# A change to a kernel

A Trainium2 kernel in raw Bass. Each change is traced through the code before it is run; then its result is given, and at the end why.

## The inputs

The reference program's inputs, by name, type and shape:

~~~text
x: float32 [32, 128, 128]
ctx_1024: float32 [32, 128, 128]
mask_BxSxS2_if1: int32 [32, 128, 128]
g_xattn: float32 [2]
g_ffn: float32 [2]
L0_xattn_Wg: float32 [128, 8]
L0_xattn_bg: float32 [8]
L0_xattn_W1: float32 [8, 128, 512]
L0_xattn_b1: float32 [8, 512]
L0_xattn_W2: float32 [8, 512, 128]
L0_xattn_b2: float32 [8, 128]
L0_ffn_router_w: float32 [128, 4]
L0_ffn_router_b: float32 [4]
L0_ffn_w1: float32 [4, 128, 512]
L0_ffn_w3: float32 [4, 128, 512]
L0_ffn_w2: float32 [4, 512, 128]
L1_xattn_Wq: float32 [128, 128]
L1_xattn_bq: float32 [128]
L1_xattn_Wk: float32 [128, 128]
L1_xattn_bk: float32 [128]
L1_xattn_Wv: float32 [128, 128]
L1_xattn_bv: float32 [128]
L1_xattn_Wo: float32 [128, 128]
L1_xattn_bo: float32 [128]
L1_ffn_w_gate: float32 [352, 128]
L1_ffn_w_up: float32 [352, 128]
L1_ffn_w_down: float32 [128, 352]
~~~

## The kernel

This version passes the check below. Parts that the changes do not touch are left out, as marked.

~~~python
import concourse.bass as bass
from concourse import mybir
from contextlib import ExitStack
fp32 = mybir.dt.float32
fp32r = mybir.dt.float32r
int32 = mybir.dt.int32
uint32 = mybir.dt.uint32
ALU = mybir.AluOpType
ACT = mybir.ActivationFunctionType
AX = mybir.AxisListType
P = 128
B, S, D = 32, 128, 128
TG = 4
NT = TG * S
NG = B // TG
NPAIR = B // 2
E0, E1, F = 8, 4, 512
FC = F // P
K0 = 2
N1 = E1 * FC
NTILE = (K0 * B * S + E0 * (NT - 1)) // NT
SLOTS = NTILE * NT
CAPT = B * S // NT
NCH = NTILE * FC
WT = 4 * F
H, DK = 16, 8
HB = 4
STK = 3 * DK
VW = DK + 1
I1 = 352
BLK = 16
LN_EPS = 1e-5
BIG = 3.0e38
MASKED = -2.0 ** 100
C_ROUND = 1.5 * 2.0 ** 22
NUDGE = 1.0 - 2.0 ** -22
LAG0 = 3
NM = 4
GROUP = 96.0
PE_AT = {"xnT": -22.71, "logits": -16.05, "up": -1.24, "down": 6.44, "cbc": 12.83, "back": 103.94, "nxT": 110.9,
         "q": 111.78, "s": 118.2, "pt": 122.48, "pv": 126.08, "onT": 144.82, "wo": 146.63, "f_xt": 181.33,
         "f_g": 184.32, "f_u": 184.68, "f_ht": 202.83, "f_dn": 210}
ACT_AT = {"xnT": -21.52, "logits": -8.93, "tanh": -0.24, "hi": 4.82, "cbc": 13.22, "nxT": 109.82, "q": 110.57,
          "exp": 120.17, "pt": 124.92, "onT": 145.21, "f_xt": 184.23, "f_g": 185.55, "f_ht": 203.96}
DVE_AT = {"mix": -37.37, "ln": -30.97, "lnx": -24.4, "xnT": -18.39, "logits": -12.72, "places": -8.44, "gated": 1.52,
          "swiglu": 3.35, "combine": 28.32, "last": 100.85, "back": 107.18, "a_ln": 107.28, "a_lnx": 108.79,
          "mask": 110.34, "q": 110.39, "max": 120.46, "o": 145.67, "wo": 149.61, "f_ln": 173.87, "f_x0": 177.59,
          "f_x2": 179.55, "f_gu": 187.21, "f_h0": 192.03, "f_h2": 196.04, "f_dn": 214.9}
POOL_AT = {"gather": -81.52, "ln": -28.71, "logits": 3.52, "lo": 4.92, "acc": 31.22, "resid": 103.86, "a_ln": 105.86,
           "f_ln": 170.25, "f_x1": 179.75, "f_x3": 184.72, "f_h1": 192.91, "f_h3": 198.01}
SP_AT = {"x": -80, "m": 86.36, "k": 107.78, "v": 117.84, "q_out": 118.22, "q_in": 134.97, "store": 233.34}
EACH = {"row": ("onT", "wo", "f_g", "f_u", "f_ht", "mask", "o", "f_gu", "v", "m"),
        "pair": ("f_xt", "f_dn", "f_ln", "f_x0", "f_x1", "f_x2", "f_x3", "f_h0", "f_h1", "f_h2", "f_h3", "store"),
        "chunk": ("up", "down", "tanh", "hi", "gated", "swiglu", "lo"),
        "expert": ("cbc", "combine", "acc"),
        "quad": ("s", "pt", "pv", "exp", "max")}
ROW_LATER = {"f_g": (0, 1.6), "f_u": (0, 1.6), "f_ht": (0, 1.2), "f_gu": (0, 2.4)}
QUAD = GROUP / 16
M_STEPS = {"s", "pt", "onT", "wo", "f_xt", "f_g", "f_u", "f_ht", "f_dn", "cbc", "xnT", "logits", "back", "nxT", "q"}
def in_order(table):
    timed = []
    for what, t in table.items():
        kind = next((k for k, names in EACH.items() if what in names), "group")
        if kind == "group":
            timed += [(t + GROUP * g, what, g) for g in range(NG)]
        elif kind == "chunk":
            timed += [(t + GROUP / N1 * q, what, q) for q in range(NG * N1)]
        elif kind == "expert":
            timed += [(t + GROUP / E1 * e, what, e) for e in range(NG * E1)]
        elif kind == "quad":
            timed += [(t + QUAD * u, what, u) for u in range(B * HB)]
        elif kind == "pair":
            timed += [(t + GROUP / 2 * p, what, p) for p in range(NPAIR)]
        elif what in ROW_LATER:
            timed += [(t + GROUP / 2 * (b // 2) + ROW_LATER[what][b % 2], what, b) for b in range(B)]
        else:
            timed += [(t + GROUP / TG * b, what, b) for b in range(B)]
    return [(what, i) for _, what, i in sorted(timed, key=lambda e: e[0])]
def numbered(order, steps):
    return {step: n for n, step in enumerate(s for s in order if s[0] in steps)}
def flamingo_kernel(nc, x, ctx, mask, g_xattn, g_ffn, Wg, bg, W1, b1, W2, b2, rw, rb, w1, w3, w2,
                    Wq, bq, Wk, bk, Wv, bv, Wo, bo, w_gate, w_up, w_down, out):
    ex = ExitStack()
    with ex:
        def sb(name, shape, dt=fp32):
            return ex.enter_context(nc.sbuf_tensor(name, shape, dt))
        def ps(name):
            return ex.enter_context(nc.psum_tensor(name, [P, NT], fp32))
        def sem(name):
            return ex.enter_context(nc.semaphore(name))
        def dram(name, shape):
            return nc.dram_tensor(name, shape, fp32, kind="Internal").ap()
        w_dram, b_dram = dram("w_dram", (E0, P, WT)), dram("b_dram", (E0, P, 8))
        xs_dram, ys_dram = dram("xs_dram", (SLOTS, D)), dram("ys_dram", (SLOTS, D))
        k_dram, q_dram = dram("k_dram", (NG, 2, HB, DK, HB * NT)), dram("q_dram", (NG, 2, HB, DK, HB * NT))
        v_dram = dram("v_dram", (B, P, H * VW))
        w1_hi, w1_lo = sb("w1_hi", [P, E1, F], fp32r), sb("w1_lo", [P, E1, F], fp32r)
        w3_hi, w3_lo = sb("w3_hi", [P, E1, F], fp32r), sb("w3_lo", [P, E1, F], fp32r)
        w2_hi, w2_lo = sb("w2_hi", [P, E1, F], fp32r), sb("w2_lo", [P, E1, F], fp32r)
        rw_sb, rw_hi, rw_lo = sb("rw_sb", [P, E1]), sb("rw_hi", [P, E1], fp32r), sb("rw_lo", [P, E1], fp32r)
        Wg_sb = sb("Wg_sb", [P, E0])
        bg_bc, rb_bc = sb("bg_bc", [P, E0]), sb("rb_bc", [P, E1])
        biasB = sb("biasB", [P, E0, 8])
        WqT, WkT, WvT, WoT = (sb(n, [P, P]) for n in ("WqT", "WkT", "WvT", "WoT"))
        qk_rows, qk_turn = sb("qk_rows", [1, 2, P]), sb("qk_turn", [1, 2, P])
        qk_bias, bv_col = sb("qk_bias", [P, 2]), sb("bv_col", [P, 1])
        bo_bc, tgbo = sb("bo_bc", [P, P]), sb("tgbo", [P, P])
        wgT, wuT, wdT = sb("wgT", [P, I1]), sb("wuT", [P, I1]), sb("wdT", [P, 3, P])
        ident, ident_r = sb("ident", [P, P]), sb("ident_r", [P, P], fp32r)
# ... lines 110 to 112 left out
        with nc.sbuf_tensor("xall", [P, B, D], fp32) as xall:
# ... lines 114 to 116 left out
        with nc.sbuf_tensor("ctxT", [P, NG, NT], fp32) as ctx_turned_in:
# ... lines 118 to 121 left out
        before, all_ones = sb("before", [P, P], fp32r), sb("all_ones", [P, P], fp32r)
# ... lines 123 to 146 left out
        cbc = [sb(f"cbc{i}", [P, NT]) for i in range(2)]
        acc, part = sb("acc", [P, NT]), sb("part", [P, NT])
        N_BIAS = E0 * FC + E0
# ... lines 150 to 158 left out
        nxT = sb("nxT", [P, NT])
        q_hi, q_lo = sb("q_hi", [P, NT], fp32r), sb("q_lo", [P, NT], fp32r)
        qst = [w[:, :].rearrange("p (i t) -> p i t", i=HB) for w in wt[0:2]]
        kst = [v.rearrange("p (i t) -> p i t", i=HB) for v in (key_stack[:, :], wt[2][:, :])]
        vst = [sb(f"vst{i}", [P, H, VW]) for i in range(2)]
        mask_sb = [sb(f"mask_sb{i}", [P, S], int32) for i in range(2)]
        mneg = [sb(f"mneg{i}", [P, S], fp32r) for i in range(2)]
        nmax = [sb(f"nmax{i}", [P, HB]) for i in range(4)]
        pr = [sb(f"pr{i}", [P, NT]) for i in range(2)]
        pT = [sb(f"pT{i}", [P, NT]) for i in range(2)]
        rinv, On, OT = sb("rinv", [P, H]), sb("On", [P, H, DK]), sb("OT", [P, P])
        bn2, mv2, ve2, rstd2 = sb("bn2", [P, 2, 6]), sb("mv2", [P, 2, 2]), sb("ve2", [P, 2]), sb("rstd2", [P, 2])
        xnf, xqT = (late[:, 2 * P * i:2 * P * (i + 1)].rearrange("p (j d) -> p j d", j=2) for i in range(2))
        sg, hh = [late[:, 4 * P + I1 * i:4 * P + I1 * (i + 1)] for i in range(2)], sb("hh", [P, 2, I1])
        hqT = sb("hqT", [P, 2, 3, P])
        room = {}
# ... lines 175 to 177 left out
        def quantising(kind, t):
            rows, n = t.shape[0], t.shape[1]
            nb = n // BLK
            v, m, amax, scale, rcp = (a[0:rows, 0:w] for a, w in zip(room[kind], (n, n, nb, nb, nb)))
            tb, vb = (a.rearrange("p (b k) -> p b k", k=BLK) for a in (t, v))
            return tb, vb, v, m, amax, scale, rcp, *(a.unsqueeze(2).broadcast_to([rows, nb, BLK]) for a in (scale, rcp))
        x_all, h_all = xnf[:, :, :].rearrange("p j d -> p (j d)"), hh[:, :, :].rearrange("p j d -> p (j d)")
        ctx_in = [a[:, :, :].rearrange("p j d -> p (j d)") for a in (xmid, nxn, xatt, nat)]
        ctx_in += [h32[0][:, :], h32[1][:, :], h32[2][:, :], part[:, :]]
        ctxT = [ctx_turned_in[:, g, :] for g in range(NG)]
        stage = [pr[0], pr[1], pT[0], pT[1]]
        k_hi, k_lo = [xn_hi[1], xn_lo[1]], [q_hi, q_lo]
        vsg = [a[:, 0:TG * H * VW].rearrange("p (j h w) -> p j h w", j=TG, h=H) for a in
               (h_all, hqT[:, :, :, :].rearrange("p a w n -> p (a w n)"))]
        attw_nat, zeros = xr[0][:, :, :], xr[1][:, :, :].rearrange("p j d -> p (j d)")
        gate_nat = nxT[:, 0:3 * P].rearrange("p (w n) -> p w n", w=3)
        up_nat, down_nat = yg[:, 0:2, :, :].rearrange("p j c d -> p (j c) d")[:, 0:3, :], yg[:, 2:4, :, :].rearrange("p j c d -> p (j c d)")[:, 0:I1]
# ... lines 195 to 198 left out
        U = [ps(f"U{i}") for i in range(2)]
        Y, OA = ps("Y"), ps("OA")
        Y0 = [Y, OA]
        O_v = OA[:, 0:H * VW].rearrange("p (h w) -> p h w", w=VW)
        M = [ps(f"M{i}") for i in range(NM)]
        zeros_made, ident_made, consts_made = sem("zeros_made"), sem("ident_made"), sem("consts_made")
        router_loaded, small_loaded, bias_loaded, attw_loaded, mlp_loaded = (sem(n) for n in ("router_loaded", "small_loaded", "bias_loaded", "attw_loaded", "mlp_loaded"))
# ... lines 206 to 216 left out
        k_full, v_full, k_hi_made, k_lo_made, v_made = (sem(n) for n in ("k_full", "v_full", "k_hi_made", "k_lo_made", "v_made"))
        k_stored, v_stored = [sem(f"k_stored{i}") for i in range(2)], [sem(f"v_stored{i}") for i in range(2)]
# ... lines 219 to 232 left out
        m_full, m_emptied = sem("m_full"), [sem(f"m_emptied{i}") for i in range(NM)]
        stats1, ve1_made, rstd1_done, ln1_done = sem("stats1"), sem("ve1_made"), sem("rstd1_done"), sem("ln1_done")
        xr_made, q_hi_done, q_lo_done, q_stored = sem("xr_made"), sem("q_hi_done"), sem("q_lo_done"), sem("q_stored")
        q_loaded, k_loaded = [sem(f"q_loaded{i}") for i in range(2)], [sem(f"k_loaded{i}") for i in range(2)]
        v_loaded, mask_loaded = [sem(f"v_loaded{i}") for i in range(2)], [sem(f"mask_loaded{i}") for i in range(2)]
        mask_made, nmax_done, pv_done, rinv_made, o_emptied = sem("mask_made"), sem("nmax_done"), sem("pv_done"), sem("rinv_made"), sem("o_emptied")
        stats2, ve2_made, rstd2_done = sem("stats2"), sem("ve2_made"), sem("rstd2_done")
        sg_made, hh_made = sem("sg_made"), sem("hh_made")
        scales_made, products_made, steps_made, pool_rounding, quantised = (
            {k: sem(f"{n}_{k}") for k in ("x", "h")} for n in ("scales_made", "products_made", "steps_made", "pool_rounding", "quantised"))
# ... lines 243 to 245 left out
        def row_bc(v, n):
            return v.rearrange("(a n) -> a n", a=1).broadcast_to([P, n])
# ... lines 248 to 256 left out
        NP = len(pieces)
        pe_order, act_order, dve_order, pool_order, sp_order = (in_order(t) for t in (PE_AT, ACT_AT, DVE_AT, POOL_AT, SP_AT))
        m_at = numbered(pe_order, M_STEPS)
        def m_bank(step):
            k = m_at[step]
            return M[k % NM], m_emptied[k % NM], k // NM
        def m_given_back(step):
            _, emptied, earlier = m_bank(step)
            return emptied, earlier + 1
        def tile_chunks():
            for n in range(NCH + 2 * FC):
                yield n, n // FC, n % FC
        block = ex.enter_context(nc.Block())
        @block.sync
        def _(sp):
            def load_piece(k):
                if k >= 4:
                    sp.wait_ge(wsplit, k - 3)
                dst, src = stage[k % 4][:, :], pieces[k][0]
                if len(src.shape) == 3:
                    dst = dst.rearrange("p (c n) -> p c n", c=FC)
                sp.dma_start(dst, src).then_inc(staged[k % 4], 16)
# ... lines 279 to 307 left out
            def keys_out(g):
                sp.wait_ge(k_lo_made, g + 1)
                rows = k_dram[g].rearrange("t j d (i n) -> t (j d i) n", i=HB)
                for t, src in ((0, k_hi), (1, k_lo)):
                    sp.dma_start(rows[t], src[g % 2][:, :].bitcast(fp32)).then_inc(k_stored[g % 2], 16)
                sp.wait_ge(v_made, g + 1)
                sp.dma_start(v_dram[g * TG:(g + 1) * TG].rearrange("j p c -> p j c"), vsg[g % 2].rearrange("p j h w -> p j (h w)")).then_inc(v_stored[g % 2], 16)
            for e in range(E0):
                sp.wait_ge(wsplit, 2 * e + 2)
                sp.dma_start(w_dram[e], wt[e % 3][:, :].bitcast(fp32)).then_inc(w_stored[e % 3], 16)
# ... lines 318 to 327 left out
            def tile_weights(i):
                if i == 0:
                    sp.wait_ge(owners_made, 1)
                    for k in range(3):
                        sp.wait_ge(w_stored[k], 16 * ((E0 + 2 - k) // 3))
                    sp.wait_ge(bias_stored, 16)
                if i >= 3:
                    sp.wait_ge(yT_made, i - 2)
                e = sp.value_load(owni[0:1, i:i + 1], min_val=0, max_val=E0 - 1)
                sp.dma_start(wt[i % 3][:, :].bitcast(fp32), w_dram[bass.ds(e, 1)].rearrange("a p n -> p (a n)")).then_inc(wt_loaded[i % 3], 16)
                sp.dma_start(bt[i % 3][:, :], b_dram[bass.ds(e, 1)].rearrange("a p n -> p (a n)")).then_inc(wt_loaded[i % 3], 16)
            def tile_inputs(i):
                if i >= 3:
                    sp.wait_ge(xs_turned, i - 2)
                sp.dma_start(xs[i % 3][:, :, :], xs_dram[i * NT:(i + 1) * NT, :].rearrange("(p j) d -> p j d", p=P)).then_inc(xs_loaded[i % 3], 16)
            def tile_result(i):
                sp.wait_ge(yn_made, i + 1)
                sp.dma_start(ys_dram[i * NT:(i + 1) * NT, :].rearrange("(p j) d -> p j d", p=P),
                             yn[i % 2][:, :].rearrange("p (j d) -> p j d", d=D)).then_inc(y_stored[i % 2], 16)
# ... lines 347 to 362 left out
            tile_result(NTILE - 2)
            tile_result(NTILE - 1)
            def values(b):
                sp.dma_start(vst[b % 2][:, :, :], v_dram[b].rearrange("p (h w) -> p h w", w=VW)).then_inc(v_loaded[b % 2], 16)
            def masks(b):
                sp.dma_start(mask_sb[b % 2][:, :], mask[b]).then_inc(mask_loaded[b % 2], 16)
            def stacked(dst, src, g, parts, loaded):
                for t, part in enumerate(parts):
                    for j in range(HB):
                        sp.dma_start(dst[g % 2][32 * j + DK * t:32 * j + DK * (t + 1), :, :].rearrange("p i n -> p (i n)").bitcast(fp32),
                                     src[g, part, j]).then_inc(loaded[g % 2], 16)
            for k in range(2):
                sp.wait_ge(k_stored[k], 16 * 2 * NG // 2)
                sp.wait_ge(v_stored[k], 16 * NG // 2)
            for g in range(2):
                stacked(kst, k_dram, g, (0, 1, 0), k_loaded)
                values(g)
                masks(g)
            for what, i in sp_order:
                if what == "x" and i >= 2:
                    sp.wait_ge(*m_given_back(("back", i - 2)))
                    sp.dma_start(xin[i % 2][:, :, :], x_v[i]).then_inc(x_loaded[i % 2], 16)
                elif what == "k" and i >= 2:
                    sp.wait_ge(m_full, m_at["s", (i - 1) * TG * HB - 1] + 1)
                    stacked(kst, k_dram, i, (0, 1, 0), k_loaded)
                elif what == "q_out":
# ... lines 389 to 398 left out
                elif what == "v" and i >= 2:
                    sp.wait_ge(pv_done, HB * (i - 1))
                    values(i)
                elif what == "m" and i >= 2:
                    sp.wait_ge(mask_made, i - 1)
                    masks(i)
                elif what == "store":
                    sp.wait_ge(*m_given_back(("f_dn", i)))
                    sp.dma_start(out[2 * i:2 * i + 2].rearrange("j s d -> s j d"), xatt[:, 2 * (i % 2):2 * (i % 2) + 2, :]).then_inc(xatt_free[i % 2], 16)
            for j in range(2):
                sp.wait_ge(xatt_free[j], 32 + 16 * (NPAIR // 2))
        @block.gpsimd
        def _(pool):
            nc.gpsimd.memset(ident[:, :], 0.0).then_inc(zeros_made, 1)
            nc.gpsimd.memset(minus_half[:, :], -0.5).then_inc(zeros_made, 1)
            nc.gpsimd.memset(lower[:, :, :], 1.0).then_inc(zeros_made, 1)
            nc.gpsimd.memset(eqA[:, 0:P // E0, :], 1.0).then_inc(zeros_made, 1)
            pool.wait_ge(zeros_made, 4)
            nc.gpsimd.affine_select(out=ident[:, :], in_=ident[:, :], compare_op=ALU.not_equal, fill=1.0, base=0,
                                    pattern=[[-1, P]], channel_multiplier=1).then_inc(ident_made, 1)
            nc.gpsimd.affine_select(out=lower[:, :, :], in_=lower[:, :, :], compare_op=ALU.is_gt, fill=0.0, base=0,
# ... lines 420 to 424 left out
            pool.wait_ge(ident_made, 4)
            nc.gpsimd.tensor_scalar(ident_r[:, :], ident[:, :], 1.0, 0.0, ALU.mult, ALU.add).then_inc(ident_made, 1)
            pool.wait_ge(statsA, 1)
            nc.gpsimd.tensor_scalar_add(veA[:, :], mvA[:, :, 1], LN_EPS).then_inc(veA_made, 1)
# ... lines 429 to 448 left out
            def quantise(kind, part, t, n):
                tb, vb, v, m, _, _, _, scale, rcp = quantising(kind, t)
                if part == 1:
                    pool.wait_ge(scales_made[kind], n + 1)
                    nc.gpsimd.tensor_tensor(vb, tb, rcp, ALU.mult).then_inc(products_made[kind], 1)
                else:
                    pool.wait_ge(steps_made[kind], n + 1)
                    nc.gpsimd.tensor_tensor(v, v, m, ALU.add).then_inc(pool_rounding[kind], 1)
                    pool.wait_ge(pool_rounding[kind], 2 * n + 1)
                    nc.gpsimd.tensor_tensor(v, v, m, ALU.subtract).then_inc(pool_rounding[kind], 1)
                    pool.wait_ge(pool_rounding[kind], 2 * n + 2)
                    nc.gpsimd.tensor_tensor(tb, vb, scale, ALU.mult).then_inc(quantised[kind], 1)
# ... lines 461 to 517 left out
        def _(act):
# ... lines 519 to 548 left out
            nc.scalar.activation(tg[:, 2:4], g_raw[:, 2:4], ACT.Copy, scale=0.5)
            nc.scalar.activation(rw_hi[:, :], rw_sb[:, :], ACT.Copy).then_inc(gains_made, 1)
            def split_hi(k):
                act.wait_ge(staged[k % 4], 16 * (k // 4 + 1))
                if 6 <= k < 2 * E0 and k % 2 == 0:
                    act.wait_ge(w_stored[k // 2 % 3], 16 * (k // 6))
                nc.scalar.activation(pieces[k][1], stage[k % 4][:, :], ACT.Copy).then_inc(wsplit_hi, 1)
            def keys_values(g):
                act.wait_ge(k_full, g + 1)
                if g >= 2:
                    act.wait_ge(k_stored[g % 2], 16 * 2 * (g // 2))
                nc.scalar.activation(k_hi[g % 2][:, :], M[g % 2][:, :], ACT.Identity, bias=qk_bias[:, 1:2]).then_inc(k_hi_made, 1)
                act.wait_ge(v_full, g + 1)
                if g >= 2:
                    act.wait_ge(v_stored[g % 2], 16 * (g // 2))
                nc.scalar.activation(vsg[g % 2][:, :, :, 0:DK], M[2 + g % 2][:, :].rearrange("p (j h d) -> p j h d", j=TG, h=H), ACT.Copy).then_inc(v_made, 1)
            for k in range(4):
                split_hi(k)
            for g in range(2):
# ... lines 568 to 574 left out
            act.wait_ge(mlp_turned, 1)
            nc.scalar.activation(wgT[:, :], U[1][:, 0:I1], ACT.Copy).then_inc(mlp_made, 1)
            act.wait_ge(mlp_turned, 2)
            nc.scalar.activation(wuT[:, :], OA[:, 0:I1], ACT.Copy).then_inc(mlp_made, 1)
            act.wait_ge(mlp_turned, 3)
            nc.scalar.activation(wdT[:, 0:2, :], Y[:, 0:2 * P].rearrange("p (c n) -> p c n", n=P), ACT.Copy)
            nc.scalar.activation(wdT[0:I1 - 2 * P, 2, :], Y[0:I1 - 2 * P, 2 * P:3 * P], ACT.Copy).then_inc(mlp_made, 1)
            def xs_hi(i):
                act.wait_ge(xs_turned, i + 1)
                if i >= 2:
                    act.wait_ge(up0_done, FC * (i - 1))
                if i == 1:
                    for k in range(2):
                        act.wait_ge(k_stored[k], 16 * 2 * NG // 2)
                nc.scalar.activation(xn_hi[i % 2][:, :], M[i % 2][:, :], ACT.Copy).then_inc(xshi_done, 1)
# ... lines 590 to 605 left out
            for what, i in act_order:
# ... lines 607 to 631 left out
                elif what == "nxT":
                    if i >= 1:
                        act.wait_ge(m_full, m_at["q", i - 1] + 1)
                    nc.scalar.activation(nxT[:, :], bank[:, :], ACT.Copy).then_inc(emptied, 1)
                elif what == "q":
                    if i >= 1:
                        act.wait_ge(q_stored, 16 * 2 * i)
                    nc.scalar.activation(q_hi[:, :], bank[:, :], ACT.Identity, bias=qk_bias[:, 0:1]).then_inc(q_hi_done, 1)
                elif what == "exp":
                    act.wait_ge(nmax_done, i + 1)
                    bank, emptied, _ = m_bank(("s", i))
                    if i >= 2:
                        act.wait_ge(m_full, m_at["pt", i - 2] + 1)
                    for r in range(HB):
                        c = slice(r * S, (r + 1) * S)
                        done = nc.scalar.activation(pr[i % 2][:, c], bank[:, c], ACT.Exp, bias=nmax[i % 4][:, r:r + 1])
                    done.then_inc(emptied, 1)
                elif what == "pt":
                    if i >= 2:
                        act.wait_ge(pv_done, i - 1)
                    nc.scalar.activation(pT[i % 2][:, :], bank[:, :], ACT.Copy).then_inc(emptied, 1)
                elif what == "onT":
                    if i >= 1:
                        act.wait_ge(m_full, m_at["wo", i - 1] + 1)
                    nc.scalar.activation(OT[:, :], bank[:, 0:P], ACT.Copy).then_inc(emptied, 1)
                elif what == "f_xt":
                    if i >= 1:
                        act.wait_ge(m_full, m_at["f_u", 2 * i - 1] + 1)
                    nc.scalar.activation(xqT[:, :, :], bank[:, 0:2 * P].rearrange("p (j n) -> p j n", j=2), ACT.Copy).then_inc(emptied, 1)
                elif what == "f_g":
                    if i >= 2:
                        act.wait_ge(hh_made, i - 1)
                    nc.scalar.activation(sg[i % 2][:, :], bank[:, 0:I1], ACT.Tanh, scale=0.5).then_inc(sg_made, 1)
                elif what == "f_ht":
                    if i >= 2:
                        act.wait_ge(m_full, m_at["f_dn", i // 2 - 1] + 1)
                    nc.scalar.activation(hqT[:, i % 2, 0:2, :], bank[:, 0:2 * P].rearrange("p (c n) -> p c n", n=P), ACT.Copy)
                    nc.scalar.activation(hqT[0:I1 - 2 * P, i % 2, 2, :], bank[0:I1 - 2 * P, 2 * P:3 * P], ACT.Copy).then_inc(emptied, 1)
        @block.vector
        def _(dve):
            steps = [0]
            def link(ins):
                steps[0] += 1
                ins.then_inc(dve_step, 1)
                dve.wait_ge(dve_step, steps[0])
            def split_lo(k):
                dve.wait_ge(wsplit_hi, k + 1)
                _, hi, lo = pieces[k]
                nc.vector.tensor_tensor(lo, stage[k % 4][:, :], hi.bitcast(fp32), ALU.subtract).then_inc(wsplit, 1)
            nc.vector.memset(zeros, 0.0)
            for v in vsg:
                nc.vector.memset(v[:, :, :, DK:VW], 1.0)
            nc.vector.memset(biasB[:, :, :], 0.0).then_inc(consts_made, 1)
            for e in range(E0):
                nc.vector.memset(iota[:, :, e:e + 1], float(e))
# ... lines 687 to 694 left out
            def keys_lo(g):
                dve.wait_ge(k_hi_made, g + 1)
                nc.vector.scalar_tensor_tensor(k_lo[g % 2][:, :], M[g % 2][:, :], qk_bias[:, 1:2], k_hi[g % 2][:, :].bitcast(fp32),
                                               ALU.add, ALU.subtract).then_inc(k_lo_made, 1)
# ... lines 699 to 707 left out
            def over_e(v):
                return v.unsqueeze(2).broadcast_to([P, B, E0])
            def over_b(v):
                return v.unsqueeze(1).broadcast_to([P, B, E0])
# ... lines 712 to 782 left out
            def xs_lo(i):
                dve.wait_ge(xshi_done, i + 1)
                nc.vector.tensor_tensor(xn_lo[i % 2][:, :], M[i % 2][:, :], xn_hi[i % 2][:, :].bitcast(fp32), ALU.subtract).then_inc(xslo_done, 1)
# ... lines 786 to 812 left out
            for what, i in dve_order:
# ... lines 814 to 909 left out
                elif what == "mask":
                    dve.wait_ge(mask_loaded[i % 2], 16 * (i // 2 + 1))
                    if i >= 2:
                        dve.wait_ge(m_full, m_at["s", (i - 1) * HB - 1] + 1)
                    nc.vector.tensor_scalar(mneg[i % 2][:, :], mask_sb[i % 2][:, :], 0, MASKED, ALU.is_equal, ALU.mult).then_inc(mask_made, 1)
                elif what == "max":
                    dve.wait_ge(m_full, m_at["s", i] + 1)
                    if i >= 4:
                        dve.wait_ge(*m_given_back(("s", i - 4)))
                    nc.vector.tensor_reduce(nmax[i % 4][:, :], m_bank(("s", i))[0][:, :].rearrange("p (h k) -> p h k", h=HB), AX.X, ALU.max, negate=True).then_inc(nmax_done, 1)
                elif what == "o":
                    dve.wait_ge(pv_done, HB * (i + 1))
                    nc.vector.reciprocal(rinv[:, :].unsqueeze(2), O_v[:, :, DK:VW]).then_inc(rinv_made, 1)
                    dve.wait_ge(rinv_made, i + 1)
                    if i >= 1:
                        dve.wait_ge(m_full, m_at["onT", i - 1] + 1)
                    nc.vector.tensor_tensor(On[:, :, :], O_v[:, :, 0:DK], rinv[:, :].unsqueeze(2).broadcast_to([P, H, DK]), ALU.mult).then_inc(o_emptied, 1)
                elif what == "wo":
                    dve.wait_ge(xr_made, i // TG + 1)
                    dve.wait_ge(xatt_free[i // 2 % 2], 16 * (i // 4 + 2))
                    nc.vector.scalar_tensor_tensor(xatt[:, i % TG, :], bank[:, 0:P], tg[:, 1:2], xr[i // TG % 2][:, i % TG, :], ALU.mult, ALU.add).then_inc(emptied, 1)
                elif what == "f_ln":
                    dve.wait_ge(*m_given_back(("wo", 2 * i + 1)))
                    for j in range(2):
                        ins = nc.vector.bn_stats(bn2[:, j, :], xatt[:, 2 * (i % 2) + j, :])
# ... lines 935 to 938 left out
                elif what == "f_x0":
                    dve.wait_ge(rstd2_done, i + 1)
                    if i >= 1:
                        dve.wait_ge(m_full, m_at["f_xt", i - 1] + 1)
                    for j in range(2):
                        ins = nc.vector.tensor_scalar(xnf[:, j, :], xatt[:, 2 * (i % 2) + j, :], mv2[:, j, 0:1], rstd2[:, j:j + 1], ALU.subtract, ALU.mult)
# ... lines 945 to 968 left out
        def _(pe):
            def product(dst, w_hi, w_lo, x_hi, x_lo, start=True, stop=True, lo_made=None):
                nc.tensor.matmul(dst, w_hi, x_hi, start=start, stop=False)
                nc.tensor.matmul(dst, w_lo, x_hi, start=False, stop=False)
                if lo_made is not None:
                    pe.wait_ge(*lo_made)
                return nc.tensor.matmul(dst, w_hi, x_lo, start=False, stop=stop)
            def router(g):
                pe.wait_ge(ctxT_made, g + 1)
                for j in range(TG):
                    b = g * TG + j
                    ins = nc.tensor.matmul(U[0][:, b * E0:(b + 1) * E0], ctxT[g][:, j * P:(j + 1) * P], Wg_sb[:, :], start=True, stop=True)
                ins.then_inc(logitsA_done, 1)
# ... lines 982 to 1011 left out
            def keys_values(g):
                if g >= 2:
                    pe.wait_ge(k_lo_made, g - 1)
                nc.tensor.matmul(M[g % 2][:, :], WkT[:, :], ctxT[g], start=True, stop=True).then_inc(k_full, 1)
                if g >= 2:
                    pe.wait_ge(v_made, g - 1)
                elif g == 1:
                    pe.wait_ge(bias_made, 1)
                for j in range(TG):
                    c = slice(j * P, (j + 1) * P)
                    ins = nc.tensor.matmul(M[2 + g % 2][:, c], ctxT[g][:, c], WvT[:, :], start=True, stop=True)
                ins.then_inc(v_full, 1)
# ... lines 1024 to 1036 left out
            def xs_turn(i):
                pe.wait_ge(xs_loaded[i % 3], 16 * (i // 3 + 1))
                if i < 2:
                    pe.wait_ge(mlp_made, 3)
                    pe.wait_ge(k_lo_made, NG)
                else:
                    pe.wait_ge(xslo_done, i - 1)
                for j in range(TG):
                    ins = nc.tensor.transpose(M[i % 2][:, j * P:(j + 1) * P], xs[i % 3][:, j, :], ident[:, :])
                ins.then_inc(xs_turned, 1)
            def down0(n):
                i, c = n // FC, n % FC
                w, cs = wt[i % 3], slice(c * P, (c + 1) * P)
                pe.wait_ge(hi0_done, n + 1)
                if c == 0 and i >= 2:
                    pe.wait_ge(yT_made, i - 1)
                product(Y0[i % 2][:, :], w[:, 2 * F:3 * F][:, cs], w[:, 3 * F:4 * F][:, cs], h_hi[n % 4][:, :], h_lo[n % 4][:, :],
                        start=(c == 0), stop=(c == FC - 1), lo_made=(lo0_done, n + 1)).then_inc(down0_done, 1)
# ... lines 1055 to 1081 left out
            for what, i in pe_order:
# ... lines 1083 to 1149 left out
                elif what == "pt":
                    pe.wait_ge(*m_given_back(("s", i)))
                    for h in range(HB):
                        c = slice(h * P, (h + 1) * P)
                        ins = nc.tensor.transpose(bank[:, c], pr[i % 2][:, c], ident[:, :])
                    ins.then_inc(m_full, 1)
                elif what == "pv":
                    b, j = i // HB, i % HB
                    if j == 0:
                        pe.wait_ge(v_loaded[b % 2], 16 * (b // 2 + 1))
                        if b > 0:
                            pe.wait_ge(o_emptied, b)
                    pe.wait_ge(*m_given_back(("pt", i)))
                    for h in range(HB):
                        ins = nc.tensor.matmul(O_v[:, HB * h + j, :], pT[i % 2][:, h * S:(h + 1) * S], vst[b % 2][:, HB * h + j, :], start=True, stop=True)
                    ins.then_inc(pv_done, 1)
                elif what == "onT":
                    pe.wait_ge(o_emptied, i + 1)
                    nc.tensor.transpose(bank[:, 0:P], On[:, :, :].rearrange("p h d -> p (h d)"), ident[:, :]).then_inc(m_full, 1)
                elif what == "wo":
                    pe.wait_ge(*m_given_back(("onT", i)))
                    nc.tensor.matmul(bank[:, 0:P], OT[:, :], WoT[:, :], start=True, stop=True).then_inc(m_full, 1)
                elif what == "f_xt":
                    pe.wait_ge(quantised["x"], i + 1)
# ... lines 1174 to 1176 left out
                elif what in ("f_g", "f_u"):
                    pe.wait_ge(*m_given_back(("f_xt", i // 2)))
                    nc.tensor.matmul(bank[:, 0:I1], xqT[:, i % 2, :], (wgT if what == "f_g" else wuT)[:, :], start=True, stop=True).then_inc(m_full, 1)
                elif what == "f_ht":
                    pe.wait_ge(quantised["h"], i // 2 + 1)
# ... lines 1182 to 1192 left out
_INS = ["x", "ctx_1024", "mask_BxSxS2_if1", "g_xattn", "g_ffn", "L0_xattn_Wg", "L0_xattn_bg", "L0_xattn_W1", "L0_xattn_b1",
# ... lines 1194 to 1196 left out
def kernel(**inputs):
# ... lines 1198 to 1203 left out
    for name in _INS:
        a = _np.ascontiguousarray(inputs[name])
        arrays[f"in_{name}"] = a
        args.append(nc.dram_tensor(f"in_{name}", a.shape, _mybir.dt.from_np(a.dtype), kind="ExternalInput").ap())
    out = nc.dram_tensor("out_dram", (B, S, D), _mybir.dt.from_np(_np.dtype("float32")), kind="ExternalOutput").ap()
# ... lines 1209 to 1211 left out
~~~

## The check

Each version is built for the chip and then run in the instruction-level simulator with its race detector on. The run must end, and the outputs must be finite and agree with the reference within bounds. A version can fail by a data race, a semaphore race, a deadlock, NaN or inf, wrong values, a read of memory that it has not written, or a refusal by the build. The simulator fills memory that was never written with NaN and refuses most reads of bytes that still belong to an earlier tile.

## Change 1, to the kernel above

~~~diff
--- before.py
+++ after.py
@@ -26,7 +26,8 @@
 H, DK = 16, 8
 HB = 4
 STK = 3 * DK
-VW = DK + 1
+CG = P // HB
+VPAD = CG - DK
 I1 = 352
 BLK = 16
 LN_EPS = 1e-5
@@ -38,25 +39,25 @@
 NM = 4
 GROUP = 96.0
 PE_AT = {"xnT": -22.71, "logits": -16.05, "up": -1.24, "down": 6.44, "cbc": 12.83, "back": 103.94, "nxT": 110.9,
-         "q": 111.78, "s": 118.2, "pt": 122.48, "pv": 126.08, "onT": 144.82, "wo": 146.63, "f_xt": 181.33,
-         "f_g": 184.32, "f_u": 184.68, "f_ht": 202.83, "f_dn": 210}
+         "q": 111.78, "s": 118.2, "pt": 122.48, "pv": 126.08, "wo": 148.2, "f_xt": 181.33,
+         "f_g": 184.32, "f_u": 184.68, "f_ht": 202.83, "f_dn": 210, "rT": 143.5}
 ACT_AT = {"xnT": -21.52, "logits": -8.93, "tanh": -0.24, "hi": 4.82, "cbc": 13.22, "nxT": 109.82, "q": 110.57,
-          "exp": 120.17, "pt": 124.92, "onT": 145.21, "f_xt": 184.23, "f_g": 185.55, "f_ht": 203.96}
+          "exp": 120.17, "pt": 124.92, "f_xt": 184.23, "f_g": 185.55, "f_ht": 203.96, "rT": 144}
 DVE_AT = {"mix": -37.37, "ln": -30.97, "lnx": -24.4, "xnT": -18.39, "logits": -12.72, "places": -8.44, "gated": 1.52,
           "swiglu": 3.35, "combine": 28.32, "last": 100.85, "back": 107.18, "a_ln": 107.28, "a_lnx": 108.79,
-          "mask": 110.34, "q": 110.39, "max": 120.46, "o": 145.67, "wo": 149.61, "f_ln": 173.87, "f_x0": 177.59,
-          "f_x2": 179.55, "f_gu": 187.21, "f_h0": 192.03, "f_h2": 196.04, "f_dn": 214.9}
+          "mask": 110.34, "q": 110.39, "max": 120.46, "o": 145.67, "wo": 150.2, "f_ln": 173.87, "f_x0": 177.59,
+          "f_x2": 179.55, "f_gu": 187.21, "f_h0": 192.03, "f_h2": 196.04, "f_dn": 214.9, "rs": 142.5}
 POOL_AT = {"gather": -81.52, "ln": -28.71, "logits": 3.52, "lo": 4.92, "acc": 31.22, "resid": 103.86, "a_ln": 105.86,
            "f_ln": 170.25, "f_x1": 179.75, "f_x3": 184.72, "f_h1": 192.91, "f_h3": 198.01}
 SP_AT = {"x": -80, "m": 86.36, "k": 107.78, "v": 117.84, "q_out": 118.22, "q_in": 134.97, "store": 233.34}
-EACH = {"row": ("onT", "wo", "f_g", "f_u", "f_ht", "mask", "o", "f_gu", "v", "m"),
+EACH = {"row": ("rT", "wo", "f_g", "f_u", "f_ht", "mask", "rs", "o", "f_gu", "v", "m"),
         "pair": ("f_xt", "f_dn", "f_ln", "f_x0", "f_x1", "f_x2", "f_x3", "f_h0", "f_h1", "f_h2", "f_h3", "store"),
         "chunk": ("up", "down", "tanh", "hi", "gated", "swiglu", "lo"),
         "expert": ("cbc", "combine", "acc"),
         "quad": ("s", "pt", "pv", "exp", "max")}
 ROW_LATER = {"f_g": (0, 1.6), "f_u": (0, 1.6), "f_ht": (0, 1.2), "f_gu": (0, 2.4)}
 QUAD = GROUP / 16
-M_STEPS = {"s", "pt", "onT", "wo", "f_xt", "f_g", "f_u", "f_ht", "f_dn", "cbc", "xnT", "logits", "back", "nxT", "q"}
+M_STEPS = {"s", "pt", "rT", "wo", "f_xt", "f_g", "f_u", "f_ht", "f_dn", "cbc", "xnT", "logits", "back", "nxT", "q"}
 def in_order(table):
     timed = []
     for what, t in table.items():
@@ -93,7 +94,7 @@
         w_dram, b_dram = dram("w_dram", (E0, P, WT)), dram("b_dram", (E0, P, 8))
         xs_dram, ys_dram = dram("xs_dram", (SLOTS, D)), dram("ys_dram", (SLOTS, D))
         k_dram, q_dram = dram("k_dram", (NG, 2, HB, DK, HB * NT)), dram("q_dram", (NG, 2, HB, DK, HB * NT))
-        v_dram = dram("v_dram", (B, P, H * VW))
+        v_dram = dram("v_dram", (B, P, P))
         w1_hi, w1_lo = sb("w1_hi", [P, E1, F], fp32r), sb("w1_lo", [P, E1, F], fp32r)
         w3_hi, w3_lo = sb("w3_hi", [P, E1, F], fp32r), sb("w3_lo", [P, E1, F], fp32r)
         w2_hi, w2_lo = sb("w2_hi", [P, E1, F], fp32r), sb("w2_lo", [P, E1, F], fp32r)
@@ -102,7 +103,6 @@
         bg_bc, rb_bc = sb("bg_bc", [P, E0]), sb("rb_bc", [P, E1])
         biasB = sb("biasB", [P, E0, 8])
         WqT, WkT, WvT, WoT = (sb(n, [P, P]) for n in ("WqT", "WkT", "WvT", "WoT"))
-        qk_rows, qk_turn = sb("qk_rows", [1, 2, P]), sb("qk_turn", [1, 2, P])
         qk_bias, bv_col = sb("qk_bias", [P, 2]), sb("bv_col", [P, 1])
         bo_bc, tgbo = sb("bo_bc", [P, P]), sb("tgbo", [P, P])
         wgT, wuT, wdT = sb("wgT", [P, I1]), sb("wuT", [P, I1]), sb("wdT", [P, 3, P])
@@ -160,13 +160,14 @@
         q_hi, q_lo = sb("q_hi", [P, NT], fp32r), sb("q_lo", [P, NT], fp32r)
         qst = [w[:, :].rearrange("p (i t) -> p i t", i=HB) for w in wt[0:2]]
         kst = [v.rearrange("p (i t) -> p i t", i=HB) for v in (key_stack[:, :], wt[2][:, :])]
-        vst = [sb(f"vst{i}", [P, H, VW]) for i in range(2)]
+        vst = [sb(f"vst{i}", [P, VPAD + H * CG]) for i in range(2)]
         mask_sb = [sb(f"mask_sb{i}", [P, S], int32) for i in range(2)]
         mneg = [sb(f"mneg{i}", [P, S], fp32r) for i in range(2)]
         nmax = [sb(f"nmax{i}", [P, HB]) for i in range(4)]
         pr = [sb(f"pr{i}", [P, NT]) for i in range(2)]
         pT = [sb(f"pT{i}", [P, NT]) for i in range(2)]
-        rinv, On, OT = sb("rinv", [P, H]), sb("On", [P, H, DK]), sb("OT", [P, P])
+        rsum, rinv, rwide = [sb(f"rsum{i}", [P, H]) for i in range(2)], sb("rinv", [P, H]), sb("rwide", [P, H, DK])
+        rT, OT = sb("rT", [P, P]), sb("OT", [P, P])
         bn2, mv2, ve2, rstd2 = sb("bn2", [P, 2, 6]), sb("mv2", [P, 2, 2]), sb("ve2", [P, 2]), sb("rstd2", [P, 2])
         xnf, xqT = (late[:, 2 * P * i:2 * P * (i + 1)].rearrange("p (j d) -> p j d", j=2) for i in range(2))
         sg, hh = [late[:, 4 * P + I1 * i:4 * P + I1 * (i + 1)] for i in range(2)], sb("hh", [P, 2, I1])
@@ -181,14 +182,15 @@
             v, m, amax, scale, rcp = (a[0:rows, 0:w] for a, w in zip(room[kind], (n, n, nb, nb, nb)))
             tb, vb = (a.rearrange("p (b k) -> p b k", k=BLK) for a in (t, v))
             return tb, vb, v, m, amax, scale, rcp, *(a.unsqueeze(2).broadcast_to([rows, nb, BLK]) for a in (scale, rcp))
+        qk_rows, qk_turn = (room["h"][0][0:1, 2 * P * i:2 * P * (i + 1)].rearrange("a (w n) -> a w n", w=2) for i in range(2))
         x_all, h_all = xnf[:, :, :].rearrange("p j d -> p (j d)"), hh[:, :, :].rearrange("p j d -> p (j d)")
         ctx_in = [a[:, :, :].rearrange("p j d -> p (j d)") for a in (xmid, nxn, xatt, nat)]
         ctx_in += [h32[0][:, :], h32[1][:, :], h32[2][:, :], part[:, :]]
         ctxT = [ctx_turned_in[:, g, :] for g in range(NG)]
         stage = [pr[0], pr[1], pT[0], pT[1]]
         k_hi, k_lo = [xn_hi[1], xn_lo[1]], [q_hi, q_lo]
-        vsg = [a[:, 0:TG * H * VW].rearrange("p (j h w) -> p j h w", j=TG, h=H) for a in
-               (h_all, hqT[:, :, :, :].rearrange("p a w n -> p (a w n)"))]
+        vsg = [a[:, 0:NT].rearrange("p (j n) -> p j n", j=TG) for a in (h_all, hqT[:, :, :, :].rearrange("p a w n -> p (a w n)"))]
+        vst_values = [v[:, VPAD:VPAD + H * CG].rearrange("p (h w) -> p h w", w=CG)[:, :, 0:DK] for v in vst]
         attw_nat, zeros = xr[0][:, :, :], xr[1][:, :, :].rearrange("p j d -> p (j d)")
         gate_nat = nxT[:, 0:3 * P].rearrange("p (w n) -> p w n", w=3)
         up_nat, down_nat = yg[:, 0:2, :, :].rearrange("p j c d -> p (j c) d")[:, 0:3, :], yg[:, 2:4, :, :].rearrange("p j c d -> p (j c d)")[:, 0:I1]
@@ -199,7 +201,6 @@
         U = [ps(f"U{i}") for i in range(2)]
         Y, OA = ps("Y"), ps("OA")
         Y0 = [Y, OA]
-        O_v = OA[:, 0:H * VW].rearrange("p (h w) -> p h w", w=VW)
         M = [ps(f"M{i}") for i in range(NM)]
         zeros_made, ident_made, consts_made = sem("zeros_made"), sem("ident_made"), sem("consts_made")
         router_loaded, small_loaded, bias_loaded, attw_loaded, mlp_loaded = (sem(n) for n in ("router_loaded", "small_loaded", "bias_loaded", "attw_loaded", "mlp_loaded"))
@@ -236,6 +237,7 @@
         q_loaded, k_loaded = [sem(f"q_loaded{i}") for i in range(2)], [sem(f"k_loaded{i}") for i in range(2)]
         v_loaded, mask_loaded = [sem(f"v_loaded{i}") for i in range(2)], [sem(f"mask_loaded{i}") for i in range(2)]
         mask_made, nmax_done, pv_done, rinv_made, o_emptied = sem("mask_made"), sem("nmax_done"), sem("pv_done"), sem("rinv_made"), sem("o_emptied")
+        vst_zeroed, rwide_made = sem("vst_zeroed"), sem("rwide_made")
         stats2, ve2_made, rstd2_done = sem("stats2"), sem("ve2_made"), sem("rstd2_done")
         sg_made, hh_made = sem("sg_made"), sem("hh_made")
         scales_made, products_made, steps_made, pool_rounding, quantised = (
@@ -311,7 +313,7 @@
                 for t, src in ((0, k_hi), (1, k_lo)):
                     sp.dma_start(rows[t], src[g % 2][:, :].bitcast(fp32)).then_inc(k_stored[g % 2], 16)
                 sp.wait_ge(v_made, g + 1)
-                sp.dma_start(v_dram[g * TG:(g + 1) * TG].rearrange("j p c -> p j c"), vsg[g % 2].rearrange("p j h w -> p j (h w)")).then_inc(v_stored[g % 2], 16)
+                sp.dma_start(v_dram[g * TG:(g + 1) * TG].rearrange("j p c -> p j c"), vsg[g % 2]).then_inc(v_stored[g % 2], 16)
             for e in range(E0):
                 sp.wait_ge(wsplit, 2 * e + 2)
                 sp.dma_start(w_dram[e], wt[e % 3][:, :].bitcast(fp32)).then_inc(w_stored[e % 3], 16)
@@ -363,7 +365,8 @@
             tile_result(NTILE - 2)
             tile_result(NTILE - 1)
             def values(b):
-                sp.dma_start(vst[b % 2][:, :, :], v_dram[b].rearrange("p (h w) -> p h w", w=VW)).then_inc(v_loaded[b % 2], 16)
+                with nc.allow_non_contiguous_dma(reason="eight values of a head to their columns of its block"):
+                    sp.dma_start(vst_values[b % 2], v_dram[b].rearrange("p (h d) -> p h d", d=DK)).then_inc(v_loaded[b % 2], 16)
             def masks(b):
                 sp.dma_start(mask_sb[b % 2][:, :], mask[b]).then_inc(mask_loaded[b % 2], 16)
             def stacked(dst, src, g, parts, loaded):
@@ -374,6 +377,7 @@
             for k in range(2):
                 sp.wait_ge(k_stored[k], 16 * 2 * NG // 2)
                 sp.wait_ge(v_stored[k], 16 * NG // 2)
+            sp.wait_ge(vst_zeroed, 2)
             for g in range(2):
                 stacked(kst, k_dram, g, (0, 1, 0), k_loaded)
                 values(g)
@@ -413,6 +417,8 @@
             nc.gpsimd.memset(minus_half[:, :], -0.5).then_inc(zeros_made, 1)
             nc.gpsimd.memset(lower[:, :, :], 1.0).then_inc(zeros_made, 1)
             nc.gpsimd.memset(eqA[:, 0:P // E0, :], 1.0).then_inc(zeros_made, 1)
+            for v in vst:
+                nc.gpsimd.memset(v[:, :], 0.0).then_inc(vst_zeroed, 1)
             pool.wait_ge(zeros_made, 4)
             nc.gpsimd.affine_select(out=ident[:, :], in_=ident[:, :], compare_op=ALU.not_equal, fill=1.0, base=0,
                                     pattern=[[-1, P]], channel_multiplier=1).then_inc(ident_made, 1)
@@ -561,7 +567,7 @@
                 act.wait_ge(v_full, g + 1)
                 if g >= 2:
                     act.wait_ge(v_stored[g % 2], 16 * (g // 2))
-                nc.scalar.activation(vsg[g % 2][:, :, :, 0:DK], M[2 + g % 2][:, :].rearrange("p (j h d) -> p j h d", j=TG, h=H), ACT.Copy).then_inc(v_made, 1)
+                nc.scalar.activation(vsg[g % 2], M[2 + g % 2][:, :].rearrange("p (j n) -> p j n", j=TG), ACT.Copy).then_inc(v_made, 1)
             for k in range(4):
                 split_hi(k)
             for g in range(2):
@@ -642,18 +648,21 @@
                     bank, emptied, _ = m_bank(("s", i))
                     if i >= 2:
                         act.wait_ge(m_full, m_at["pt", i - 2] + 1)
+                    b, j = i // HB, i % HB
+                    if j == 0 and b >= 2:
+                        act.wait_ge(rinv_made, b - 1)
                     for r in range(HB):
                         c = slice(r * S, (r + 1) * S)
-                        done = nc.scalar.activation(pr[i % 2][:, c], bank[:, c], ACT.Exp, bias=nmax[i % 4][:, r:r + 1])
+                        done = nc.scalar.activation(pr[i % 2][:, c], bank[:, c], ACT.Exp, bias=nmax[i % 4][:, r:r + 1], accum_out=rsum[b % 2][:, HB * r + j:HB * r + j + 1])
                     done.then_inc(emptied, 1)
                 elif what == "pt":
                     if i >= 2:
                         act.wait_ge(pv_done, i - 1)
                     nc.scalar.activation(pT[i % 2][:, :], bank[:, :], ACT.Copy).then_inc(emptied, 1)
-                elif what == "onT":
+                elif what == "rT":
                     if i >= 1:
-                        act.wait_ge(m_full, m_at["wo", i - 1] + 1)
-                    nc.scalar.activation(OT[:, :], bank[:, 0:P], ACT.Copy).then_inc(emptied, 1)
+                        act.wait_ge(o_emptied, i)
+                    nc.scalar.activation(rT[:, :], bank[:, 0:P], ACT.Copy).then_inc(emptied, 1)
                 elif what == "f_xt":
                     if i >= 1:
                         act.wait_ge(m_full, m_at["f_u", 2 * i - 1] + 1)
@@ -679,8 +688,6 @@
                 _, hi, lo = pieces[k]
                 nc.vector.tensor_tensor(lo, stage[k % 4][:, :], hi.bitcast(fp32), ALU.subtract).then_inc(wsplit, 1)
             nc.vector.memset(zeros, 0.0)
-            for v in vsg:
-                nc.vector.memset(v[:, :, :, DK:VW], 1.0)
             nc.vector.memset(biasB[:, :, :], 0.0).then_inc(consts_made, 1)
             for e in range(E0):
                 nc.vector.memset(iota[:, :, e:e + 1], float(e))
@@ -917,13 +924,19 @@
                     if i >= 4:
                         dve.wait_ge(*m_given_back(("s", i - 4)))
                     nc.vector.tensor_reduce(nmax[i % 4][:, :], m_bank(("s", i))[0][:, :].rearrange("p (h k) -> p h k", h=HB), AX.X, ALU.max, negate=True).then_inc(nmax_done, 1)
+                elif what == "rs":
+                    dve.wait_ge(*m_given_back(("s", HB * i + HB - 1)))
+                    nc.vector.reciprocal(rinv[:, :], rsum[i % 2][:, :]).then_inc(rinv_made, 1)
+                    dve.wait_ge(rinv_made, i + 1)
+                    if i >= 1:
+                        dve.wait_ge(m_full, m_at["rT", i - 1] + 1)
+                    nc.vector.tensor_copy(rwide[:, :, :], rinv[:, :].unsqueeze(2).broadcast_to([P, H, DK])).then_inc(rwide_made, 1)
                 elif what == "o":
                     dve.wait_ge(pv_done, HB * (i + 1))
-                    nc.vector.reciprocal(rinv[:, :].unsqueeze(2), O_v[:, :, DK:VW]).then_inc(rinv_made, 1)
-                    dve.wait_ge(rinv_made, i + 1)
+                    dve.wait_ge(*m_given_back(("rT", i)))
                     if i >= 1:
-                        dve.wait_ge(m_full, m_at["onT", i - 1] + 1)
-                    nc.vector.tensor_tensor(On[:, :, :], O_v[:, :, 0:DK], rinv[:, :].unsqueeze(2).broadcast_to([P, H, DK]), ALU.mult).then_inc(o_emptied, 1)
+                        dve.wait_ge(m_full, m_at["wo", i - 1] + 1)
+                    nc.vector.tensor_tensor(OT[:, :], OA[:, 0:P], rT[:, :], ALU.mult).then_inc(o_emptied, 1)
                 elif what == "wo":
                     dve.wait_ge(xr_made, i // TG + 1)
                     dve.wait_ge(xatt_free[i // 2 % 2], 16 * (i // 4 + 2))
@@ -1160,14 +1173,15 @@
                         if b > 0:
                             pe.wait_ge(o_emptied, b)
                     pe.wait_ge(*m_given_back(("pt", i)))
-                    for h in range(HB):
-                        ins = nc.tensor.matmul(O_v[:, HB * h + j, :], pT[i % 2][:, h * S:(h + 1) * S], vst[b % 2][:, HB * h + j, :], start=True, stop=True)
+                    for r in range(HB):
+                        block = VPAD + CG * (HB * r + j) - DK * j
+                        ins = nc.tensor.matmul(OA[CG * r:CG * (r + 1), 0:S], vst[b % 2][:, block:block + CG], pT[i % 2][:, r * S:(r + 1) * S], start=(j == 0), stop=(j == HB - 1))
                     ins.then_inc(pv_done, 1)
-                elif what == "onT":
+                elif what == "rT":
+                    pe.wait_ge(rwide_made, i + 1)
+                    nc.tensor.transpose(bank[:, 0:P], rwide[:, :, :].rearrange("p h d -> p (h d)"), ident[:, :]).then_inc(m_full, 1)
+                elif what == "wo":
                     pe.wait_ge(o_emptied, i + 1)
-                    nc.tensor.transpose(bank[:, 0:P], On[:, :, :].rearrange("p h d -> p (h d)"), ident[:, :]).then_inc(m_full, 1)
-                elif what == "wo":
-                    pe.wait_ge(*m_given_back(("onT", i)))
                     nc.tensor.matmul(bank[:, 0:P], OT[:, :], WoT[:, :], start=True, stop=True).then_inc(m_full, 1)
                 elif what == "f_xt":
                     pe.wait_ge(quantised["x"], i + 1)
~~~

### Trace

1. The diff in order.
 - Constants: `VW` goes; `CG = 32` and `VPAD = 24` come.
 - Schedules: `onT` goes and `rT` comes (PE 143.5, ACT 144). `rs` is added on DVE at 142.5. `wo` moves on PE from 146.63 to 148.2 and on DVE from 149.61 to 150.2. `EACH` and `M_STEPS` are renamed to match.
 - `v_dram` becomes (B, P, P), and `qk_rows`/`qk_turn` become views of `room["h"][0]`.
 - `vst` becomes [P, 536]. `rsum`, `rwide` and `rT` are new, `On` goes, `vsg` narrows to 512 columns, and `vst_values` is a strided view.
 - `O_v` goes. Semaphores `vst_zeroed` and `rwide_made` are new.
 - SP: the V store is plain, the V load is strided, and there is a wait on `vst_zeroed`.
 - Pool: two memsets of `vst`.
 - ACT: the V copy changes, exp gains `accum_out` and a wait on `rinv_made`, and `rT` replaces `onT`.
 - DVE: the ones memset goes, `rs` is added, and `o` writes `OT`.
 - PE: pv accumulates four quadrants of `OA`, `rT` transposes `rwide`, and `wo` waits on `o_emptied`.

2. Block addressing in `vst`. The block start is `VPAD + CG * (HB * r + j) - DK * j`.
 - For r=0, j=0 it is 24..56, with values at 24..32.
 - For r=0, j=3 it is 24+96-24 = 96..128, with head 3 at 120..128. Head 2 sits at 88..96 and is just outside.
 - For r=3, j=3 it is 24+480-24 = 480..512, with head 15 at 504..512.
 - All other columns come from the Pool memset, and SP waits `vst_zeroed` 2 before its first load. Both buffers are therefore fully written before use.

3. pv output. `OA[32r:32r+32, 0:128]` receives head 4r+j on partitions 32r+8j..+8, which is h*8+d. Do the four `start=(j == 0)` matmuls clear one another's bits? The Trainium skill's PSUM page puts the zero region at bank × written quadrant, and each r owns one quadrant. j=1..3 add zeros plus their own eight rows. The next row's j=0 waits `o_emptied` b. No conflict remains here.

4. Softmax sums. For row b, exp writes `rsum[b % 2]` column 4r+j, the same head number that pv uses. Reuse at b=2 waits `rinv_made` 1, which is the reciprocal of row 0; at b=31 it waits 30, row 29. `rs` waits the release of `s` 4i+3, carried by the last exp of the row on the in-order ACT queue. All sixteen columns are written by then.

5. `rinv` → `rwide` → `rT`.
 - The copy waits `rinv_made` i+1, and for i≥1 it waits the previous `rT` transpose through `m_full`.
 - PE waits `rwide_made` i+1.
 - The ACT copy waits `o_emptied` i before overwriting `rT`.
 - `o` waits pv_done 4(i+1), the release of `rT` i, and PE's `wo` i-1 before overwriting `OT`.
 - Shapes are [128,128] throughout, with one PSUM operand in the multiply. The product `OT[h*8+d, q]` is the layout that `wo` took before. The data path closes.

6. V staging. `vsg` is dense now, so the removed ones memset leaves no unread column. ACT writes all 512 columns before `v_made`, and the store follows that. The code that fills and reads `qk_rows` is left out, as are the `room` definitions, so that alias cannot be settled here.

7. Queue order around `rT`. In row-relative time PE has s(4b+4) 142.2, rT 143.5, pv(4b+3) 144.08, pt(4b+4) 146.48, then s(4b+5) and wo(b) near 148.2. ACT has pt(4b+3) 142.92, rT 144, exp(4b+4) 144.17. DVE has rs 142.5, max(4b+4) 144.46, o 145.67. `rs` needs exp(4b+3) at 138.17, which needs max at 138.46 on DVE, ahead of `rs`. `o` needs rT and pv, both obtainable. The `rT` bank needs the release four M steps back, roughly pt(4b+2). No cycle in this stretch.

8. The moved `wo` has another reader of its release: `f_ln` on DVE, which begins `dve.wait_ge(*m_given_back(("wo", 2 * i + 1)))`. The releasing increment is in the DVE `wo` branch, `... ALU.mult, ALU.add).then_inc(emptied, 1)`. Both run on DVE, so `wo` 2i+1 must stand before `f_ln` i in `dve_order`. Does it still?
 - `wo` is a "row" step: time t + 24·b. `f_ln` is a "pair" step: time t + 48·p.
 - Before: wo(1) = 149.61 + 24 = 173.61, and f_ln(0) = 173.87. `wo` came first, by 0.26.
 - After: wo(1) = 150.2 + 24 = 174.2, and f_ln(0) is still 173.87. `f_ln` now comes first.
 - Middle, p=8: wo(17) = 558.2 against f_ln(8) = 557.87. Last, p=15: wo(31) = 894.2 against f_ln(15) = 893.87. The inversion holds for every pair.

9. Could another increment satisfy the f_ln(0) wait? `m_given_back` asks for `earlier + 1` on the bank of wo(1), which is the release of that very filling. Fillings of a bank form a chain, and the next use of the bank needs this same release. Earlier fillings supply only `earlier` increments. DVE runs its stream in order and stops at the wait, so the `wo` instruction behind it is never reached. `in_order` sorts only by time, and no printed line moves `wo` ahead. The left-out lines at the loop head could hold generic waits, but the order comes from `in_order`, which is printed in full.

10. Remaining place: the Pool `f_ln` at 170.25 is a pair step. Its body is left out and is likely fed from DVE statistics. The store waits `f_dn`, far later. These only stall behind DVE. PE then stops too, once it needs banks that DVE should release.

11. Weighing. The new attention data path holds wherever its lines are printed, and the `qk_rows` alias remains unseen. The DVE self-wait is certain on every schedule: f_ln(0) at 173.87 waits for wo(1) at 174.2 on its own queue. The forecast is a deadlock in the first pair, before any output of that pair is stored.

Verdict before the run: it deadlocks (chance of passing: 3 in 100).

### Result

The version deadlocked.

~~~text
DeadlockException: Deadlock detected!
simulate(): machine quiescent with 14 timeline(s) still parked — deadlock:
  Core 0: DVE waits for ACT, ACT waits for DVE.
  Core 0: DVE is stuck at I-6803 (BNStats, kernel.py:947): m_emptied1 (Sem213) is 9 and must be >= 10. ACT I-3593 (Activation, kernel.py:620) would add 1, but comes 17 instructions after I-3571, where ACT is stuck; 120 more instructions would add to it.
  Core 0: ACT is stuck at I-3571 (EventSemaphore, just before kernel.py:656): nmax_done (Sem233) is 9 and must be >= 10. DVE I-6814 (TensorReduce, kernel.py:926) w
~~~

## Trying a fix

Step 8 found it. Line 947 is `f_ln` 0; `m_emptied1 >= 10` is `wo` 1's release, M step 37, behind it on DVE. ACT's 9 of 10 `nmax_done` follows. Moving `f_ln` past 174.2 keeps the new `wo` times and restores the order for every pair.

~~~diff
--- before.py
+++ after.py
@@ -46,5 +46,5 @@
 DVE_AT = {"mix": -37.37, "ln": -30.97, "lnx": -24.4, "xnT": -18.39, "logits": -12.72, "places": -8.44, "gated": 1.52,
           "swiglu": 3.35, "combine": 28.32, "last": 100.85, "back": 107.18, "a_ln": 107.28, "a_lnx": 108.79,
-          "mask": 110.34, "q": 110.39, "max": 120.46, "o": 145.67, "wo": 150.2, "f_ln": 173.87, "f_x0": 177.59,
+          "mask": 110.34, "q": 110.39, "max": 120.46, "o": 145.67, "wo": 150.2, "f_ln": 174.3, "f_x0": 177.59,
           "f_x2": 179.55, "f_gu": 187.21, "f_h0": 192.03, "f_h2": 196.04, "f_dn": 214.9, "rs": 142.5}
 POOL_AT = {"gather": -81.52, "ln": -28.71, "logits": 3.52, "lo": 4.92, "acc": 31.22, "resid": 103.86, "a_ln": 105.86,
~~~

At 174.3 `f_ln` follows `wo` 1 at 174.2 and still precedes `max` 9 at 174.46 and `f_x0` at 177.59. The same gaps recur each pair, and no other DVE step is crossed. Bank numbers stay. Pool's `f_ln` now waits behind `wo` 1, whose printed inputs stand earlier on every queue. The remaining risk is a later fault in the unseen `qk_rows` alias or the new attention path, which the deadlock may have hidden. Chance of passing: 86 in 100.

The patched version passed the check.

The pass confirms that `f_ln` at 174.3, behind each pair's odd `wo`, ends the deadlock and that no hidden fault stops the check; the patched version was not run on a chip. It cures the fault: no wait or line of the change is given up. A DVE `wo` time just below 149.87 would also mend it. What the forecast says of Pool's `f_ln` rests on its left-out body.

## Why change 1 failed

An in-order engine cannot pass a wait whose release stands behind it on the same queue. The Trainium skill's PSUM page states the rule: the VectorE queue is strict FIFO. The same wait stood in the passing kernel, protected only by the schedule: wo(1) at 173.61 came ahead of f_ln(0) at 173.87. A chip would hang too (not run).

The trace in hindsight. The forecast was right. Step 8 decided it, and the same inversion for pairs 8 and 15 recounts correctly. Step 9 rightly kept another release from meeting the wait.

Steps 6 and 10 rested partly on left-out lines: the `qk_rows` alias, and a Pool body "likely fed from DVE statistics". The failing run stopped in the first pair and did not settle them. The patched version, which differs from the failing one only in the DVE time of `f_ln`, settles the alias, the quadrant accumulation of step 3 and the `rT` ordering of step 7 as far as the simulator checks them.

To carry over. When a step's time moves in a schedule sorted by time, recompute its place on the same engine against every step that waits for its increment and every step whose increment it waits for. Include each kind's period and offset: here the slack was only 0.26.
